# A change to a kernel

A Trainium2 kernel in raw Bass for eight cores. Each change is traced through the code before it is run; then its result is given, and at the end why.

## The inputs

From the reference program:

~~~python
kernel_name = 'mk_seq_postln_d1_jaxref_1024_c1c411'
~~~

The reference program's inputs, by name, type and shape, before any split over the cores:

~~~text
L0_attn_hidden_states: float32 [4, 4096, 1024]
L0_attn_Wq: float32 [256, 1024]
L0_attn_Wk: float32 [256, 1024]
L0_attn_Wv: float32 [1024, 1024]
L0_attn_Wo: float32 [1024, 1024]
L0_attn_gamma: float32 [16]
L0_attn_beta: float32 [16]
L0_ffn_Wp1: float32 [1024, 128]
L0_ffn_bp1: float32 [128]
L0_ffn_Wp2: float32 [128, 8]
L0_ffn_bp2: float32 [8]
L0_ffn_W1: float32 [8, 1024, 2048]
L0_ffn_b1: float32 [8, 2048]
L0_ffn_W2: float32 [8, 2048, 1024]
L0_ffn_b2: float32 [8, 1024]
L0_ffn_Wo: float32 [1024, 1024]
L0_ffn_bo: float32 [1024]
~~~

## The kernel

This version passes the check below. Parts that the changes do not touch are left out, as marked.

~~~python
import numpy as np
import concourse.bass as bass
import concourse.mybir as mybir
from concourse.bass_utils import run_bass_kernel_spmd
from contextlib import ExitStack
F32 = mybir.dt.float32
BF16 = mybir.dt.bfloat16
I32 = mybir.dt.int32
AF = mybir.ActivationFunctionType
ALU = mybir.AluOpType
AX = mybir.AxisListType
B, T, D = 4, 4096, 1024
H, FD, HD = 16, 16, 64
F = 2048
E = 8
NAV = 128
EPS_LN = 1e-5
EPS_Z = 1e-10
NO = 16
NX = 6
VW = 65
POS = [4 * ((c // 2) % 4) + 2 * (c // 8) + c % 2 for c in range(H)]
HEAD = [POS.index(p) for p in range(H)]
C_SC, C_ME, C_MO, C_M, C_OMM, C_EPS, C_EPS4 = 0, 1, 2, 3, 4, 5, 6
C_M8, C_GB, C_XL, C_WP2, C_BP1, C_BP2, C_B1, C_B2 = 8, 268, 300, 308, 316, 317, 325, 341
C_E8, C_ONE, C_N = 349, 357, 485
T_ORDER = [("kq", 0), ("qfT", 0), ("qfT", 1), ("kq", 1), ("rt", 0)]
for _i in range(NO):
    T_ORDER += [("kq", _i + 2)] if _i + 2 < NO else []
    T_ORDER += [("oT", _i)]
    T_ORDER += [("qfT", 2 * _i + 2)] if _i + 1 < NO else []
    T_ORDER += [("rt", {1: 2, 2: 4, 3: 6}[_i])] if _i in (1, 2, 3) else []
    T_ORDER += [("qfT", 2 * _i + 3)] if _i + 1 < NO else []
    T_ORDER += [("rt", {0: 1, 1: 3, 2: 5}[_i])] if _i in (0, 1, 2) else []
    T_ORDER += [("x1T", _i - 12)] if _i >= 12 else []
T_AT = {u: n for n, u in enumerate(T_ORDER)}
NT = len(T_ORDER)
def p_o(i, half):
    return half if i == 0 else 3 * i + 1 + half
def p_wo(i):
    return 3 * i + 6 if i < NO - 1 else 49
def p_out(i):
    return 50 + i
def g_h(st, ft):
    return 28 * st + ft
def g_x1T(st, tc):
    return 28 * st + 16 + tc
def g_r(st, dt):
    return 28 * st + (20 if st < 3 else 16) + dt
SEMS = ("iota setup cst wo wo2_0 wo2_1 qf_last one wkc wqc qk_ps v_ps st_ps sq var std cr v kf pre pre8 stot "
        "sfree qf8 eo eoz xlb t_ps t s_ps s p_ps p qf mask var1 std1 rstd1 x1 wp rt1 rt2 rt3 rt4 rt5 idx bias "
        "w2 g_ps g bo xb var2 std2 rstd2 y st0 st1 m0 wk0 wk1 wk2 wk3 wq0 wq1 wq2 wq3 wv0 wv1 wv2 wv3 "
        "x0 x1b x2 x3 x4 x5 xr0 xr1 xr2 w1").split()
def build_nc():
    nc = bass.Bass("TRN2", target_bir_lowering=False)
    d = {}
    for name, shape in [
        ("xo", [NO, 128, 1024]), ("xw", [NO, 128, 1024]), ("xres", [T // 2, D]), ("xl", [128, 8]),
        ("cmask", [1, 1]), ("wq", [128, 2048]), ("wk", [128, 2048]), ("wv", [128, 8192]), ("wo", [128, 8192]),
        ("gamma", [1, FD]), ("beta", [1, FD]),
        ("wp1", [128, 1024]), ("bp1", [128, 1]), ("wp2", [NAV, E]), ("bp2", [1, E]),
        ("W1", [E * 1024, F]), ("W2", [E * F, D]), ("b1", [E * 128, 16]), ("b2", [E * 128, 8]),
        ("wo2", [128, 8192]), ("bo", [1, D]),
    ]:
        d[name] = nc.dram_tensor(name, shape, F32, kind="ExternalInput").ap()
    out_h = nc.dram_tensor("out", [T // 2, D], F32, kind="ExternalOutput").ap()
    with ExitStack() as stack:
        en = stack.enter_context
        WP = en(nc.sbuf_tensor("wproj", [128, 18432], BF16))
        WO = en(nc.sbuf_tensor("wo_h", [128, 8192], BF16))
        VX = en(nc.sbuf_tensor("vx", [128, NO * 1040], BF16))
        XN = en(nc.sbuf_tensor("xn", [128, NO * 768], BF16))
        PRE = en(nc.sbuf_tensor("pre", [128, NO * 1300], BF16))
        FQ = en(nc.sbuf_tensor("feat", [128, 2 * 2176], BF16))
        QFT = en(nc.sbuf_tensor("qfT", [128, 2 * 2048], BF16))
        KQ = en(nc.sbuf_tensor("kq", [128, 2 * 896], BF16))
        ATT = en(nc.sbuf_tensor("att", [128, 2 * 2048], BF16))
        XR = en(nc.sbuf_tensor("xr", [128, 3 * 1024], F32))
        OSB = en(nc.sbuf_tensor("osb", [128, 2 * 1024], BF16))
        OT0 = en(nc.sbuf_tensor("oT", [128, 1024], BF16))
        X1T = en(nc.sbuf_tensor("x1T", [128, 4096], BF16))
        CF = en(nc.sbuf_tensor("cf", [128, C_N], F32))
        ident = en(nc.sbuf_tensor("ident", [128, 128], BF16))
        one = en(nc.sbuf_tensor("one", [128, 1], BF16))
        io = en(nc.sbuf_tensor("io", [128, 48], I32))
        tmp = en(nc.sbuf_tensor("tmp", [128, 64], F32))
        st = en(nc.sbuf_tensor("st", [128, 128], F32))
        rtf = en(nc.sbuf_tensor("rtf", [128, 256], F32))
        rtb = en(nc.sbuf_tensor("rtb", [128, 48], BF16))
        idx = en(nc.sbuf_tensor("idx", [128, 32], I32))
        p01 = en(nc.psum_tensor("p01", [128, 1024], F32))
        p23 = en(nc.psum_tensor("p23", [128, 1024], F32))
        p45 = en(nc.psum_tensor("p45", [128, 1024], F32))
        p67 = en(nc.psum_tensor("p67", [128, 1024], F32))
        s = {nm: en(nc.semaphore("s_" + nm)) for nm in SEMS}
        blk = en(nc.Block())
        wqk3 = WP[:, 0:4096].rearrange("p (k n) -> p k n", n=512)
# ... lines 98 to 100 left out
        HSB = WO
# ... lines 102 to 104 left out
        OT = [OT0[:], XN[:, 9728:10752]]
# ... lines 106 to 111 left out
        RT = XN[:, 8192:12288]
        kf = [FQ[:, 2176 * i:2176 * (i + 1)] for i in range(2)]
        XB = FQ[:, 0:4096].bitcast(F32)
        soth = QFT[:, 0:2600].bitcast(F32)
        YO = QFT[:, 0:4096].bitcast(F32)
# ... lines 117 to 120 left out
        WP1 = WP[:, 16384:18432].bitcast(F32)
        qfl8 = OSB[0:1, 0:128]
        xnl = OSB[0:1, 128:512]
        stf = X1T[:, 0:2600].bitcast(F32)
        STOT = X1T[:, 2600:3900]
        olast = OSB[0:1, 1024:2048]
        iod = X1T[:, 0:256].bitcast(I32)
        att = [ATT[:, 2048 * i:2048 * (i + 1)] for i in range(2)]
        BO = WP[:, 16384:18432].bitcast(F32)
# ... lines 130 to 143 left out
        gb = sb + tb
        xsem = [s[n] for n in ("x0", "x1b", "x2", "x3", "x4", "x5")]
        def stcol(pos):
            return p01[:, (pos // 7) * 512 + (pos % 7) * 65:][:, 0:65] if pos < 14 else sthi[:, (pos - 14) * 65:][:, 0:65]
        def window(a, off, dims):
            return bass.AP(a.tensor, a.offset + off, [[a.ap[0][0], a.ap[0][1]]] + dims)
        @blk.gpsimd
        def _(eng):
# ... lines 152 to 156 left out
            def load_x(ci):
                if ci >= NX:
                    eng.wait_ge(s["v_ps"], 2 * (ci - NX) + 2)
                src = d["xo"][ci] if ci < NO else d["xw"][ci - NO]
                eng.dma_start(xt[ci % NX], src).then_inc(xsem[ci % NX], 16)
            def own_rows(j):
                eng.wait_ge(s["pre"], j + 1)
                if j == 0:
                    eng.wait_ge(s["setup"], 1)
                eng.tensor_tensor(pre[j][:, 1040:1300], pre[j][:, 1040:1300], mask8, ALU.mult).then_inc(s["pre8"], 1)
# ... lines 167 to 179 left out
            def even_odd(i):
                x4 = xe[i % 2].rearrange("p (b a g f) -> p b a g f", a=2, g=8, f=16)
                q4 = xn[i][:, 0:256].rearrange("p (b g f) -> p b g f", g=8, f=16)
                if i >= 2:
                    eng.wait_ge(s["t_ps"], T_AT["kq", i - 2] + 1)
                if i == 0:
                    eng.wait_ge(s["kf"], 2 * NO)
                for a in range(2):
                    ins = eng.tensor_copy(x4[:, :, a, a::2, :], q4[:, :, a::2, :])
                ins.then_inc(s["eo"], 1)
            def masks(i, u0):
                for u in (u0, u0 + 1):
                    eng.wait_ge(s["s"], 4 * i + u + 1)
                    a4 = att[i % 2][:, 512 * u:512 * (u + 1)]
                    eng.affine_select(a4, a4, pattern=[[0, 4], [1, 128]], compare_op=ALU.is_ge, fill=0.0,
                                      base=0, channel_multiplier=-1).then_inc(s["mask"], 1)
            def load_w1(k):
                eng.indirect_dma_start(W1E[:, 2048 * k:2048 * (k + 1)], None, d["W1"],
                                       bass.IndirectOffsetOnAxis(ap=idx[:, k:k + 1], axis=0)).then_inc(s["w1"], 16)
            def load_w2(f):
                eng.wait_ge(s["p_ps"], p_o((2048 * (f + 1) - 1) // 2600, 1) + 1)
                eng.indirect_dma_start(W2E[:, 1024 * f:1024 * (f + 1)], None, d["W2"],
                                       bass.IndirectOffsetOnAxis(ap=idx[:, 8 + f:9 + f], axis=0)).then_inc(s["w2"], 16)
# ... lines 203 to 208 left out
            for i in range(NO):
# ... lines 210 to 222 left out
                    load_w1(2 * i - 7)
                if i in (9, 10, 11, 12):
                    for f in range(3 * (i - 9), 3 * (i - 9) + 3):
                        load_w2(f)
                if i == 13:
                    for f in range(12, 14):
                        load_w2(f)
                if i == 14:
                    for f in range(14, 16):
                        load_w2(f)
                    eng.wait_ge(s["t_ps"], T_AT["kq", 10] + 1)
                    eng.dma_start(WO2[:, 0:4096], d["wo2"][:, 0:4096]).then_inc(s["wo2_0"], 16)
                    eng.dma_start(WO2[:, 4096:8192], d["wo2"][:, 4096:8192]).then_inc(s["wo2_1"], 16)
            eng.wait_ge(s["bo"], 1)
            eng.wait_ge(s["t_ps"], T_AT["qfT", 2 * NO - 1] + 1)
            for i in range(NO):
                eng.wait_ge(s["x1"], i + 1)
                if i >= 2:
                    eng.wait_ge(s["var2"], i - 1)
                eng.tensor_tensor(XB[:, 1024 * (i % 2):1024 * (i % 2 + 1)], vx[i][:, 0:1024], BO,
                                  ALU.add).then_inc(s["xb"], 1)
        @blk.sync
        def _(eng):
            for j in range(4):
                eng.dma_start(wstage[0][:, 512 * j:512 * (j + 1)],
                              d["wk"][:, 512 * j:512 * (j + 1)]).then_inc(s["wk%d" % j], 16)
            for off, nm, n in ((C_GB, "gamma", 16), (C_GB + 16, "beta", 16), (C_M, "cmask", 1), (C_BP2, "bp2", 8)):
                eng.dma_start(CF[:, off:off + n], d[nm].broadcast_to([128, n])).then_inc(s["cst"], 16)
            for off, nm, n in ((C_XL, "xl", 8), (C_WP2, "wp2", 8), (C_BP1, "bp1", 1)):
                eng.dma_start(CF[:, off:off + n], d[nm]).then_inc(s["cst"], 16)
            for j in range(4):
                eng.dma_start(wstage[1][:, 512 * j:512 * (j + 1)],
                              d["wq"][:, 512 * j:512 * (j + 1)]).then_inc(s["wq%d" % j], 16)
            eng.wait_ge(s["v_ps"], 4 * NO)
            eng.dma_start(WP1, d["wp1"]).then_inc(s["wp"], 16)
            for i in range(NO):
                if i == 2:
                    eng.wait_ge(s["t_ps"], T_AT["rt", 0] + 1)
                if i == 6:
                    eng.wait_ge(s["t_ps"], T_AT["rt", 5] + 1)
                    eng.dma_start(BO, d["bo"].broadcast_to([128, D])).then_inc(s["m0"], 16)
                if i >= 3:
                    eng.wait_ge(s["x1"], i - 2)
                eng.dma_start(xr[i % 3], d["xres"][128 * i:128 * (i + 1), :]).then_inc(s["xr%d" % (i % 3)], 16)
            for i in range(NO):
                eng.wait_ge(s["y"], i + 1)
                eng.dma_start(out_h[128 * i:128 * (i + 1), :],
                              YO[:, 1024 * (i % 2):1024 * (i % 2 + 1)]).then_inc(s["st%d" % (i % 2)], 16)
            eng.wait_ge(s["st0"], 8 * 16)
            eng.wait_ge(s["st1"], 8 * 16)
        @blk.tensor
        def _(eng):
            def project(ci):
                x = xt[ci % NX]
                eng.wait_ge(xsem[ci % NX], 16 * (ci // NX + 1))
                if ci == 0:
                    eng.wait_ge(s["wkc"], 4)
                if ci == NO:
                    eng.wait_ge(s["wqc"], 4)
                if ci >= 2:
                    eng.wait_ge(s["cr"], ci - 1)
                c0 = 256 if ci < NO else 0
                for k in range(8):
                    ins = eng.matmul(qkb[ci % 2][:, c0:512], x[:, 128 * k:128 * (k + 1)], wqk3[:, k, c0:512],
                                     start=(k == 0), stop=(k == 7))
                ins.then_inc(s["qk_ps"], 1)
                for w in range(2):
                    n = 2 * ci + w
                    if n >= 3:
                        eng.wait_ge(s["v"], n - 2)
                    for k in range(8):
                        if n == 0 and k % 2 == 0:
                            eng.wait_ge(s["wv%d" % (k // 2)], 16)
                        ins = eng.matmul(vb[n % 3], x[:, 128 * k:128 * (k + 1)], wv3[:, k, 512 * w:512 * (w + 1)],
                                         start=(k == 0), stop=(k == 7))
                    ins.then_inc(s["v_ps"], 1)
            def state(ci):
                v = vx[ci % NO]
                f = kf[ci % 2]
                eng.wait_ge(s["kf"], ci + 1)
                eng.wait_ge(s["v"], 2 * ci + 2)
                if ci == 0:
                    eng.wait_ge(s["one"], 1)
                if ci >= NO:
                    eng.wait_ge(s["pre"], ci - NO + 1)
                for pos in range(H):
                    c = HEAD[pos]
                    eng.matmul(stcol(pos), f[:, 128 * c:128 * (c + 1)], v[:, VW * pos:VW * (pos + 1)],
                               start=(ci == 0 and pos in (0, 7, 14)), stop=False, skip_group_check=True)
# ... lines 312 to 326 left out
            state(2 * NO - 1)
            def tuse(name, i):
                n = T_AT[name, i]
                if n >= 2:
                    eng.wait_ge(s["t"], n - 1)
                return tb[n % 2]
            def kq(i):
                t = tuse("kq", i).bitcast(BF16)
                eng.wait_ge(s["qf8"], i + 1)
                eng.wait_ge(s["eo"], i + 1)
                for b in range(2):
                    eng.transpose(t[:, 128 * b:128 * (b + 1)], xn[i][:, 256 + 128 * b:384 + 128 * b], ident[:])
                for b in range(4):
                    eng.transpose(t[:, 256 + 128 * b:384 + 128 * b], xe[i % 2][:, 128 * b:128 * (b + 1)], ident[:])
                eng.transpose(t[:, 768:896], kf[i % 2][:, 2048:2176], ident[:]).then_inc(s["t_ps"], 1)
            def qfT(i, half):
                t = tuse("qfT", 2 * i + half).bitcast(BF16)
                eng.wait_ge(s["qf"], i + 1)
                for p in range(8):
                    c = HEAD[8 * half + p]
                    ins = eng.transpose(t[:, 128 * p:128 * (p + 1)], kf[i % 2][:, 128 * c:128 * (c + 1)], ident[:])
                ins.then_inc(s["t_ps"], 1)
            def scores(i, u):
                n = 4 * i + u
                if u == 0:
                    eng.wait_ge(s["t"], T_AT["kq", i] + 1)
                if n >= 2:
                    eng.wait_ge(s["s"], n - 1)
                for b in range(2):
                    ins = eng.matmul(sb[n % 2][:, 256 * b:256 * (b + 1)], kT[i % 2][32 * u:32 * (u + 1), 128 * b:128 * (b + 1)],
                                     qeo[i % 2][32 * u:32 * (u + 1), 256 * b:256 * (b + 1)], start=True, stop=True,
                                     skip_group_check=True, tile_position=(32 * u, 0))
                ins.then_inc(s["s_ps"], 1)
            def output(i, half):
                n = p_o(i, half)
                if n >= 2:
                    eng.wait_ge(s["p"], n - 1)
                else:
                    eng.wait_ge(s["sfree"], 1)
                eng.wait_ge(s["t"], T_AT["qfT", 2 * i + half] + 1)
                if half == 0:
                    eng.wait_ge(s["pre8"], i + 1)
                bank = pp[n % 2]
                for u in (2 * half, 2 * half + 1):
                    o = bank[:, 512 * (u % 2):512 * (u % 2) + 260]
                    for j in range(4):
                        pos = 4 * u + j
                        eng.matmul(o[:, 65 * j:65 * (j + 1)], QFT[:, 2048 * (i % 2) + 128 * pos:2048 * (i % 2) + 128 * (pos + 1)],
                                   pre[i][:, 65 * pos:65 * (pos + 1)], start=(j == 0), stop=False, skip_group_check=True)
                for u in (2 * half, 2 * half + 1):
                    o = bank[:, 512 * (u % 2):512 * (u % 2) + 260]
                    eng.matmul(o, qf8T[i % 2][32 * u:32 * (u + 1), :], pre[i][32 * u:32 * (u + 1), 1040:1300],
                               start=False, stop=False, skip_group_check=True, tile_position=(32 * u, 0))
                for u in (2 * half, 2 * half + 1):
                    o = bank[:, 512 * (u % 2):512 * (u % 2) + 260]
                    eng.wait_ge(s["mask"], 4 * i + u + 1)
                    for j in range(4):
                        pos = 4 * u + j
                        ins = eng.matmul(o[:, 65 * j:65 * (j + 1)], att[i % 2][:, 128 * pos - 0:128 * (pos + 1)],
                                         vx[i][:, 65 * pos:65 * (pos + 1)], start=False, stop=(j == 3), skip_group_check=True)
                ins.then_inc(s["p_ps"], 1)
            def oT(i):
                t = tuse("oT", i).bitcast(BF16)
                eng.wait_ge(s["p"], p_o(i, 1) + 1)
                for k in range(8):
                    ins = eng.transpose(t[:, 128 * k:128 * (k + 1)], OSB[:, 1024 * (i % 2) + 128 * k:1024 * (i % 2) + 128 * (k + 1)],
                                        ident[:])
                ins.then_inc(s["t_ps"], 1)
            def wo(i, w):
                n = p_wo(i)
                if w == 0:
                    eng.wait_ge(s["p"], n - 1)
                    eng.wait_ge(s["t"], T_AT["oT", i] + 1)
                for k in range(8):
                    ins = eng.matmul(pp[n % 2][:, 512 * w:512 * (w + 1)], OT[i % 2][:, 128 * k:128 * (k + 1)],
                                     WO[:, 1024 * k + 512 * w:1024 * k + 512 * (w + 1)], start=(k == 0), stop=(k == 7))
                if w == 1:
                    ins.then_inc(s["p_ps"], 1)
            def x1T(t, i):
                eng.wait_ge(s["x1"], i + 1)
                for k in range(8):
                    ins = eng.transpose(t[:, 128 * k:128 * (k + 1)], vx[i][:, 128 * k:128 * (k + 1)], ident[:])
                return ins
            def router(n):
                if n == 0:
                    t = tuse("rt", 0)
                    eng.wait_ge(s["qf_last"], 1)
                    for c in range(17):
                        src = qfl[:, 128 * c:128 * (c + 1)] if c < 16 else qfl8
                        ins = eng.matmul(t[:, c:c + 1], src, one[0:1, 0:1], start=True, stop=True)
                    ins.then_inc(s["t_ps"], 1)
                    return
                t = tuse("rt", n)
                if n == 1:
                    eng.wait_ge(s["p"], 4)
                    for k in range(8):
                        ins = eng.matmul(t[:, k:k + 1], olast[:, 128 * k:128 * (k + 1)], one[0:1, 0:1], start=True, stop=True)
                elif n == 2:
                    eng.wait_ge(s["t"], T_AT["rt", 1] + 1)
                    for m in range(8):
                        for k in range(8):
                            ins = eng.matmul(t[:, m:m + 1], WO[:, 1024 * k + 128 * m:1024 * k + 128 * (m + 1)],
                                             rtb[:, 32 + k:33 + k], start=(k == 0), stop=(k == 7))
                elif n == 3:
                    eng.wait_ge(s["rt1"], 1)
                    ins = eng.matmul(t[:, 0:1], onesf, rtf[:, 16:17], start=True, stop=True)
                elif n == 4:
                    eng.wait_ge(s["rt2"], 1)
                    ins = eng.matmul(t[:, 0:1], onesf, rtf[:, 34:35], start=True, stop=True)
                elif n == 5:
                    eng.wait_ge(s["rt3"], 1)
                    for k in range(8):
                        ins = eng.matmul(t[:, 0:1], WP1[:, 128 * k:128 * (k + 1)], rtf[:, 40 + k:41 + k],
                                         start=(k == 0), stop=(k == 7))
                else:
                    eng.wait_ge(s["t"], T_AT["rt", 5] + 1)
                    ins = eng.matmul(t[:, 0:8], rtf[:, 64:192], CF[:, C_WP2:C_WP2 + 8], start=True, stop=True)
                ins.then_inc(s["t_ps"], 1)
            def router_out(half):
                if half == 0:
                    eng.wait_ge(s["stot"], 1)
                    eng.wait_ge(s["t"], T_AT["rt", 0] + 1)
                eng.wait_ge(s["p"], half + 1)
                bank = pp[half]
                for u in (2 * half, 2 * half + 1):
                    o = bank[0:1, 512 * (u % 2):512 * (u % 2) + 260]
                    for j in range(4):
                        pos = 4 * u + j
                        c = HEAD[pos]
                        eng.matmul(o[:, 65 * j:65 * (j + 1)], rtb[:, 8 + c:9 + c], STOT[:, 65 * pos:65 * (pos + 1)],
                                   start=(j == 0), stop=False, skip_group_check=True)
                    ins = eng.matmul(o, rtb[32 * u:32 * (u + 1), 24:25], STOT[32 * u:32 * (u + 1), 1040:1300],
                                     start=False, stop=True, skip_group_check=True, tile_position=(32 * u, 0))
                ins.then_inc(s["p_ps"], 1)
            eng.wait_ge(s["v"], 4 * NO)
            eng.wait_ge(s["cr"], 2 * NO + 1)
            kq(0)
            scores(0, 0)
            scores(0, 1)
            qfT(0, 0)
            qfT(0, 1)
            scores(0, 2)
            scores(0, 3)
            kq(1)
            router(0)
            eng.wait_ge(s["wo"], 16)
            for i in range(NO):
                output(i, 0)
                output(i, 1)
                if i + 2 < NO:
                    kq(i + 2)
                if i + 1 < NO:
                    scores(i + 1, 0)
                    scores(i + 1, 1)
                if i == 0:
                    router_out(0)
                    router_out(1)
                else:
                    wo(i - 1, 0)
                oT(i)
                if i + 1 < NO:
                    qfT(i + 1, 0)
                    scores(i + 1, 2)
                    scores(i + 1, 3)
                if i in (1, 2, 3):
                    router(2 * i)
                if i > 0:
                    wo(i - 1, 1)
                if i + 1 < NO:
                    qfT(i + 1, 1)
                if i in (0, 1, 2):
                    router(2 * i + 1)
                if i >= 12:
                    x1T(tuse("x1T", i - 12).bitcast(BF16), i - 12).then_inc(s["t_ps"], 1)
            wo(NO - 1, 0)
            wo(NO - 1, 1)
            x1t3 = X1T[:].rearrange("p (k t) -> p k t", t=512)
            def guse(n):
                if n >= 4:
                    eng.wait_ge(s["g"], n - 3)
                return gb[n % 4]
            eng.wait_ge(s["t"], NT)
            eng.wait_ge(s["s"], 4 * NO)
            eng.wait_ge(s["w1"], 8 * 16)
            for sc in range(4):
                if sc > 0:
                    eng.wait_ge(s["g"], g_x1T(sc - 1, 3) + 1)
                for ft in range(16):
                    g = guse(g_h(sc, ft))
                    for k in range(8):
                        ins = eng.matmul(g, W1E[:, 2048 * k + 128 * ft:2048 * k + 128 * (ft + 1)], x1t3[:, k, :],
                                         start=(k == 0), stop=(k == 7))
                    ins.then_inc(s["g_ps"], 1)
                if sc < 3:
                    for tc in range(4):
                        g = guse(g_x1T(sc, tc))
                        x1T(g.bitcast(BF16), 4 * sc + 4 + tc).then_inc(s["g_ps"], 1)
                if sc == 0:
                    eng.wait_ge(s["w2"], 16 * 16)
                for dt in range(8):
                    g = guse(g_r(sc, dt))
                    for f in range(16):
                        if dt == 0:
                            eng.wait_ge(s["g"], g_h(sc, f) + 1)
# ... lines 531 to 533 left out
                for tc in range(4):
                    n = p_out(4 * sc + tc)
                    eng.wait_ge(s["p"], n - 1)
                    for w in range(2):
                        for k in range(8):
# ... lines 539 to 542 left out
                            ins = eng.matmul(pp[n % 2][:, 512 * w:512 * (w + 1)], RT[:, 512 * k + 128 * tc:512 * k + 128 * (tc + 1)],
                                             WO2[:, 1024 * k + 512 * w:1024 * k + 512 * (w + 1)], start=(k == 0), stop=(k == 7))
                    ins.then_inc(s["p_ps"], 1)
        @blk.scalar
        def _(eng):
            def project(ci):
# ... lines 549 to 553 left out
                for w in range(2):
# ... lines 555 to 558 left out
                    v3 = vx[ci % NO].rearrange("p (h c) -> p h c", c=VW)
                    eng.copy(v3[:, 8 * w:8 * (w + 1), 0:64],
                             vb[n % 3].rearrange("p (h c) -> p h c", c=64)).then_inc(s["v"], 1)
                eng.wait_ge(s["var"], ci + 1)
                eng.activation(tmp[:, c0 // 16:32], st[:, 32 + c0 // 16:64], AF.Sqrt, bias=CF[:, C_EPS:C_EPS + 1],
                               scale=1.0 / 16).then_inc(s["std"], 1)
            def prefix(j):
                eng.wait_ge(s["st_ps"], NO + j)
                lo = p01[:].rearrange("p (a n) -> p a n", n=512)[:, :, 0:455]
                if j == 0:
                    eng.copy(soth[:, 0:910].rearrange("p (a n) -> p a n", n=455), lo)
                    eng.copy(soth[:, 910:1300], sthi)
                    eng.drain()
                    eng.activation(lo, lo, AF.Identity, scale=CF[:, C_M:C_M + 1])
                    eng.activation(sthi, sthi, AF.Identity, scale=CF[:, C_M:C_M + 1])
                    eng.drain()
                sc = CF[:, C_SC:C_SC + 1]
                eng.activation(pre[j][:, 0:910].rearrange("p (a n) -> p a n", n=455), lo, AF.Identity, scale=sc)
                eng.activation(pre[j][:, 910:1300], sthi, AF.Identity, scale=sc).then_inc(s["pre"], 1)
            eng.wait_ge(s["setup"], 1)
            for ci in range(2 * NO):
                project(ci)
                if ci > NO:
                    prefix(ci - NO - 1)
            eng.wait_ge(s["qk_ps"], 2 * NO + 1)
            eng.activation(sqb[0:1, 0:256], qkb[0][0:1, 0:256], AF.Square).then_inc(s["sq"], 1)
            prefix(NO - 1)
            eng.wait_ge(s["var"], 2 * NO + 1)
            eng.activation(tmp[0:1, 0:16], st[0:1, 32:48], AF.Sqrt, bias=CF[0:1, C_EPS:C_EPS + 1],
                           scale=1.0 / 16).then_inc(s["std"], 1)
            def tuse(name, i):
                n = T_AT[name, i]
                eng.wait_ge(s["t_ps"], n + 1)
                return tb[n % 2]
            def kq(i):
                t = tuse("kq", i).bitcast(BF16)
                if i >= 2:
                    eng.wait_ge(s["p_ps"], p_o(i - 2, 1) + 1)
                eng.copy(KQ[:, 896 * (i % 2):896 * (i % 2 + 1)], t[:, 0:896]).then_inc(s["t"], 1)
            def qfT(i, half):
                t = tuse("qfT", 2 * i + half).bitcast(BF16)
                if i == 0:
                    eng.wait_ge(s["sfree"], 1)
                if i >= 2:
                    eng.wait_ge(s["p_ps"], p_o(i - 2, half) + 1)
                eng.copy(QFT[:, 2048 * (i % 2) + 1024 * half:2048 * (i % 2) + 1024 * (half + 1)], t).then_inc(s["t"], 1)
            def scores(i, u):
                n = 4 * i + u
                eng.wait_ge(s["s_ps"], n + 1)
                if i >= 2:
                    eng.wait_ge(s["p_ps"], p_o(i - 2, u // 2) + 1)
                eng.activation(att[i % 2][:, 512 * u:512 * (u + 1)], sb[n % 2], AF.Square, scale=0.25).then_inc(s["s"], 1)
            def oT(i):
                t = tuse("oT", i).bitcast(BF16)
                if i >= 2:
                    eng.wait_ge(s["p_ps"], p_wo(i - 2) + 1)
                eng.copy(OT[i % 2], t).then_inc(s["t"], 1)
            def x1T(t, tc):
                return eng.copy(X1T[:].rearrange("p (k t) -> p k t", t=512)[:, :, 128 * tc:128 * (tc + 1)],
                                t.rearrange("p (k t) -> p k t", t=128))
            def std1(i):
                eng.wait_ge(s["var1"], i + 1)
                o = 8 * (i % 2)
                eng.activation(st[:, o + 2:o + 3], st[:, o + 1:o + 2], AF.Sqrt, bias=CF[:, C_EPS:C_EPS + 1],
                               scale=1.0).then_inc(s["std1"], 1)
            def norm1(i):
                o = 8 * (i % 2)
                eng.wait_ge(s["rstd1"], i + 1)
                eng.activation(vx[i][:, 0:1024], xr[i % 3], AF.Identity, bias=st[:, o + 4:o + 5],
                               scale=st[:, o + 3:o + 4]).then_inc(s["x1"], 1)
            def router(n):
                t = tuse("rt", n)
                if n == 0:
                    eng.copy(rtb[:, 8:25], t[:, 0:17]).then_inc(s["t"], 1)
                elif n == 1:
                    eng.copy(rtb[:, 32:40], t[:, 0:8]).then_inc(s["t"], 1)
                elif n == 2:
                    eng.copy(rtf[:, 0:8], t[:, 0:8]).then_inc(s["t"], 1)
                elif n == 3:
                    eng.activation(rtf[:, 17:18], t[:, 0:1], AF.Copy, bias=0.0, scale=1.0 / D).then_inc(s["t"], 1)
                elif n == 4:
                    eng.activation(rtf[:, 35:36], t[:, 0:1], AF.Sqrt, bias=CF[:, C_EPS:C_EPS + 1],
                                   scale=1.0 / D).then_inc(s["t"], 1)
                elif n == 5:
                    eng.activation(rtf[:, 64:192], t[:, 0:1].broadcast_to([128, 128]), AF.Gelu,
                                   bias=CF[:, C_BP1:C_BP1 + 1]).then_inc(s["t"], 1)
                else:
                    eng.copy(rtf[:, 200:208], t[:, 0:8]).then_inc(s["t"], 1)
            kq(0)
            scores(0, 0)
            scores(0, 1)
            qfT(0, 0)
            qfT(0, 1)
            scores(0, 2)
            scores(0, 3)
            kq(1)
            router(0)
            for i in range(NO):
                if i + 2 < NO:
                    kq(i + 2)
                if i + 1 < NO:
                    scores(i + 1, 0)
                    scores(i + 1, 1)
                if i >= 3:
                    norm1(i - 3)
                oT(i)
                if i + 1 < NO:
                    qfT(i + 1, 0)
                    scores(i + 1, 2)
                    scores(i + 1, 3)
                if i >= 2:
                    std1(i - 2)
                if i in (1, 2, 3):
                    router(2 * i)
                if i + 1 < NO:
                    qfT(i + 1, 1)
                if i in (0, 1, 2):
                    router(2 * i + 1)
                if i >= 12:
                    x1T(tuse("x1T", i - 12).bitcast(BF16), i - 12).then_inc(s["t"], 1)
            norm1(NO - 3)
            def gwait(n):
                eng.wait_ge(s["g_ps"], n + 1)
                return gb[n % 4]
            eng.wait_ge(s["bias"], 32)
            for sc in range(4):
                for ft in range(16):
                    g = gwait(g_h(sc, ft))
                    if sc == 0 and ft == 0:
                        eng.wait_ge(s["p_ps"], p_wo(NO - 1) + 1)
                    eng.activation(HSB[:, 512 * ft:512 * (ft + 1)], g, AF.Gelu,
                                   bias=CF[:, C_B1 + ft:C_B1 + ft + 1]).then_inc(s["g"], 1)
                    if sc == 0 and ft == 3:
                        std1(NO - 2)
                        std1(NO - 1)
                        norm1(NO - 2)
                        norm1(NO - 1)
                if sc < 3:
                    for tc in range(4):
                        x1T(gwait(g_x1T(sc, tc)).bitcast(BF16), tc).then_inc(s["g"], 1)
                for dt in range(8):
                    g = gwait(g_r(sc, dt))
                    eng.activation(RT[:, 512 * dt:512 * (dt + 1)], g, AF.Identity,
                                   bias=CF[:, C_B2 + dt:C_B2 + dt + 1]).then_inc(s["g"], 1)
                for n in range(4 * sc - 1 if sc > 0 else 0, 4 * sc + 3 if sc < 3 else NO):
                    o = 8 * (n % 2)
                    eng.wait_ge(s["var2"], n + 1)
                    eng.activation(st[:, o + 2:o + 3], st[:, o + 1:o + 2], AF.Sqrt, bias=CF[:, C_EPS4:C_EPS4 + 1],
                                   scale=1.0).then_inc(s["std2"], 1)
                    if n >= 2:
# ... lines 709 to 713 left out
        def _(eng):
            eng.wait_ge(s["iota"], 1)
            eng.tensor_scalar(ident[:], iod, 0, None, ALU.is_equal)
            eng.memset(one[:], 1.0)
            eng.memset(onesf, 1.0)
# ... lines 719 to 740 left out
            def center(src, c0, j, done):
                w3 = src[:, 512 * j:512 * (j + 1)].rearrange("p (g f) -> p g f", f=16)
                eng.reduce_sum(st[:, 96:128].unsqueeze(2), w3, axis=AX.X)
                eng.drain()
                eng.tensor_scalar(st[:, 64:96], st[:, 96:128], 1.0 / 16, None, ALU.mult)
                eng.drain()
                eng.tensor_tensor(wqk3[:, 2 * j:2 * j + 2, c0:c0 + 256].rearrange("p k (h f) -> p k h f", f=16),
                                  w3.rearrange("p (k h) f -> p k h f", k=2),
                                  st[:, 64:96].rearrange("p (k h) -> p k h", k=2).unsqueeze(3).broadcast_to([128, 2, 16, 16]),
                                  ALU.subtract).then_inc(done, 1)
# ... lines 751 to 756 left out
            def var(ci, P, c0, c1):
                g0, g1 = c0 // 16, c1 // 16
                eng.wait_ge(s["sq"], ci + 1)
                if ci >= 1:
                    eng.wait_ge(s["std"], ci)
                eng.reduce_sum(st[0:P, 32 + g0:32 + g1].unsqueeze(2),
                               sqb[0:P, c0:c1].rearrange("p (g f) -> p g f", f=16), axis=AX.X).then_inc(s["var"], 1)
# ... lines 764 to 778 left out
            def shift(dst, P, c0, c1):
                eng.tensor_tensor(dst, cgb[0:P, c0:c1].rearrange("p (g f) -> p g f", f=16),
                                  bet[0:P].unsqueeze(1).broadcast_to([P, 16, 16]), ALU.add)
            def wrap(x):
                x3 = x.rearrange("p (g f) -> p g f", f=24)
                eng.drain()
                eng.tensor_copy(x3[:, :, 16:24], x3[:, :, 0:8])
                eng.drain()
            def small_features(dst8, x):
                for b in range(2):
                    ins = eng.tensor_tensor(window(dst8, 16 * b, [[32, 4], [8, 2], [1, 8]]),
                                            window(x, 192 * b, [[48, 4], [24, 2], [1, 8]]),
                                            window(x, 192 * b + 8, [[48, 4], [24, 2], [1, 8]]), ALU.mult)
                return ins
            def main_features(dst, x):
                return eng.tensor_tensor(dst.rearrange("p (h d i) -> p h d i", d=8, i=16),
                                         window(x, 0, [[24, 16], [0, 8], [1, 16]]),
                                         window(x, 0, [[24, 16], [1, 8], [1, 16]]), ALU.mult)
            def key_features(ci):
                k3 = kx[ci % 2].rearrange("p (g f) -> p g f", f=24)[:, :, 0:16]
                shift(k3, 128, 256, 512)
                if ci >= NO:
                    shift(xn[ci - NO][:, 0:256].rearrange("p (g f) -> p g f", f=16), 128, 0, 256)
                wrap(kx[ci % 2])
                if ci >= NO:
                    eng.tensor_copy(xn[ci - NO][:, 256:512].rearrange("p (g f) -> p g f", f=16), k3)
                if ci >= 2:
                    eng.wait_ge(s["st_ps"], ci - 1)
                small_features(kf[ci % 2][:, 2048:2176], kx[ci % 2])
                main_features(kf[ci % 2][:, 0:2048], kx[ci % 2]).then_inc(s["kf"], 1)
# ... lines 809 to 818 left out
            def query_small(i):
                if i >= 2:
                    eng.wait_ge(s["t_ps"], T_AT["kq", i - 2] + 1)
                eng.tensor_copy(qx[i % 2].rearrange("p (g f) -> p g f", f=24)[:, :, 0:16],
                                xn[i][:, 0:256].rearrange("p (g f) -> p g f", f=16))
                wrap(qx[i % 2])
                small_features(kf[i % 2][:, 2048:2176], qx[i % 2]).then_inc(s["qf8"], 1)
            def query_features(i):
                if i >= 2:
                    eng.wait_ge(s["t_ps"], T_AT["qfT", 2 * (i - 2) + 1] + 1)
                main_features(kf[i % 2][:, 0:2048], qx[i % 2]).then_inc(s["qf"], 1)
            eng.wait_ge(s["st_ps"], 2 * NO - 1)
# ... lines 831 to 853 left out
            def divide(bank, P, dst, n):
                o4 = bank[0:P].rearrange("p (a n) -> p a n", n=512)[:, :, 0:260].rearrange("p a (j c) -> p a j c", c=65)
                z4 = tmp[0:P, 0:8].rearrange("p (a j) -> p a j", j=4).unsqueeze(3)
                r4 = tmp[0:P, 8:16].rearrange("p (a j) -> p a j", j=4).unsqueeze(3)
                eng.wait_ge(s["p_ps"], n + 1)
                eng.tensor_scalar(z4, o4[:, :, :, 64:65], EPS_Z, None, ALU.add)
                eng.drain()
                eng.reciprocal(r4, z4)
                eng.drain()
                eng.tensor_tensor(dst.rearrange("p (a j c) -> p a j c", j=4, c=64), o4[:, :, :, 0:64],
                                  r4.broadcast_to([P, 2, 4, 64]), ALU.mult).then_inc(s["p"], 1)
                eng.drain()
            def residual(i):
                n = p_wo(i)
                y = xr[i % 3]
                eng.wait_ge(s["p_ps"], n + 1)
                eng.wait_ge(s["xr%d" % (i % 3)], 16 * (i // 3 + 1))
                eng.tensor_tensor(y, y, pp[n % 2][:], ALU.add).then_inc(s["p"], 1)
            def var1(i):
                o = 8 * (i % 2)
                y = xr[i % 3]
                eng.bn_stats(st[:, 16:22], y[:, 0:512])
                eng.bn_stats(st[:, 22:28], y[:, 512:1024])
                eng.drain()
                if i >= 2:
                    eng.wait_ge(s["x1"], i - 1)
                eng.bn_aggr(st[:, o:o + 2], st[:, 16:28]).then_inc(s["var1"], 1)
            def rstd1(i):
                o = 8 * (i % 2)
                eng.wait_ge(s["std1"], i + 1)
                eng.reciprocal(st[:, o + 3:o + 4], st[:, o + 2:o + 3])
                eng.drain()
                eng.scalar_tensor_tensor(st[:, o + 4:o + 5], st[:, o:o + 1], -1.0, st[:, o + 3:o + 4],
                                         ALU.mult, ALU.mult).then_inc(s["rstd1"], 1)
            def router(n):
                if n == 2:
                    eng.wait_ge(s["t"], T_AT["rt", 2] + 1)
                    eng.tensor_tensor(rtf[:, 8:16], rtf[:, 0:8], CF[:, C_XL:C_XL + 8], ALU.add)
                    eng.drain()
                    eng.reduce_sum(rtf[:, 16:17], rtf[:, 8:16], axis=AX.X).then_inc(s["rt1"], 1)
                elif n == 3:
                    eng.wait_ge(s["t"], T_AT["rt", 3] + 1)
                    eng.tensor_scalar(rtf[:, 18:26], rtf[:, 8:16], rtf[:, 17:18], None, ALU.subtract)
                    eng.drain()
                    eng.tensor_tensor(rtf[:, 26:34], rtf[:, 18:26], rtf[:, 18:26], ALU.mult)
                    eng.drain()
                    eng.reduce_sum(rtf[:, 34:35], rtf[:, 26:34], axis=AX.X).then_inc(s["rt2"], 1)
                elif n == 4:
                    eng.wait_ge(s["t"], T_AT["rt", 4] + 1)
                    eng.wait_ge(s["wp"], 16)
                    eng.reciprocal(rtf[:, 36:37], rtf[:, 35:36])
                    eng.drain()
                    eng.tensor_scalar(rtf[:, 40:48], rtf[:, 18:26], rtf[:, 36:37], None, ALU.mult).then_inc(s["rt3"], 1)
                else:
                    eng.wait_ge(s["t"], T_AT["rt", 6] + 1)
                    eng.tensor_tensor(rtf[:, 208:216], rtf[:, 200:208], CF[:, C_BP2:C_BP2 + 8], ALU.add)
                    eng.drain()
                    eng.tensor_reduce(rtf[:, 216:217], rtf[:, 208:216], axis=AX.X, op=ALU.max)
                    eng.drain()
                    eng.tensor_scalar(rtf[:, 224:232], rtf[:, 208:216], rtf[:, 216:217], None, ALU.is_ge)
                    eng.drain()
                    eng.scalar_tensor_tensor(rtf[:, 232:240], rtf[:, 224:232], -8.0, CF[:, C_E8:C_E8 + 8], ALU.mult, ALU.add)
                    eng.drain()
                    eng.tensor_reduce(rtf[:, 217:218], rtf[:, 232:240], axis=AX.X, op=ALU.min)
                    eng.drain()
                    eng.tensor_scalar(rtf[:, 218:219], rtf[:, 217:218], 1024.0, None, ALU.mult)
                    eng.tensor_scalar(rtf[:, 219:220], rtf[:, 217:218], 2048.0, None, ALU.mult)
                    eng.tensor_scalar(rtf[:, 220:221], rtf[:, 217:218], 128.0, None, ALU.mult)
                    eng.drain()
                    eng.tensor_scalar(idx[:, 0:8], io[:, 16:24], rtf[:, 218:219], None, ALU.add)
                    eng.tensor_scalar(idx[:, 8:24], io[:, 24:40], rtf[:, 219:220], None, ALU.add)
                    eng.tensor_scalar(idx[:, 24:25], io[:, 0:1], rtf[:, 220:221], None, ALU.add)
                    eng.drain().then_inc(s["idx"], 1)
            for i in range(NO):
                if i >= 2:
                    residual(i - 2)
                for half in range(2):
                    divide(pp[p_o(i, half) % 2], 128, OSB[:, 1024 * (i % 2) + 512 * half:1024 * (i % 2) + 512 * (half + 1)],
                           p_o(i, half))
                if i == 0:
                    divide(pp[0], 1, olast[:, 0:512], 2)
                    divide(pp[1], 1, olast[:, 512:1024], 3)
                if i >= 3:
                    rstd1(i - 3)
                if i + 2 < NO:
                    query_features(i + 2)
                if i == 10:
                    eng.wait_ge(s["m0"], 16)
                    eng.tensor_scalar(BO, BO, 0.15, None, ALU.mult).then_inc(s["bo"], 1)
                if i == 2:
                    router(3)
                if i >= 2:
                    var1(i - 2)
                if i in (1, 2, 3):
                    router(2 * i)
                if i + 3 < NO:
                    query_small(i + 3)
            rstd1(NO - 3)
            for i in (NO - 2, NO - 1):
                residual(i)
                eng.drain()
                var1(i)
            rstd1(NO - 2)
            rstd1(NO - 1)
            def rstd2(n):
                o = 8 * (n % 2)
                eng.wait_ge(s["std2"], n + 1)
                eng.reciprocal(st[:, o + 3:o + 4], st[:, o + 2:o + 3])
                eng.drain()
                eng.scalar_tensor_tensor(st[:, o + 4:o + 5], st[:, o:o + 1], -1.0, st[:, o + 3:o + 4],
                                         ALU.mult, ALU.mult).then_inc(s["rstd2"], 1)
            for i in range(NO):
                o = 8 * (i % 2)
                y = xr[i % 3]
                n = p_out(i)
                if i == 0:
                    eng.wait_ge(s["x1"], NO)
                elif i % 4 == 0:
                    rstd2(i - 1)
                if i >= 3:
                    eng.wait_ge(s["y"], i - 2)
                eng.wait_ge(s["p_ps"], n + 1)
                eng.wait_ge(s["xb"], i + 1)
                eng.scalar_tensor_tensor(y, pp[n % 2][:], 0.15, XB[:, 1024 * (i % 2):1024 * (i % 2 + 1)],
# ... lines 978 to 988 left out
_NC_CACHE = []
def kernel(**inputs):
    X = np.asarray(inputs["L0_attn_hidden_states"], dtype=np.float32)
# ... lines 992 to 1007 left out
    def rows(w):
        return np.ascontiguousarray(w.reshape(8, 128, -1).transpose(1, 0, 2).reshape(128, -1))
# ... lines 1010 to 1021 left out
    def chunks(x):
        return np.ascontiguousarray(x.reshape(NO, 128, 8, 128).transpose(0, 3, 2, 1).reshape(NO, 128, 1024))
# ... lines 1024 to 1045 left out
~~~

## The check

Each version is built for the chip and then run in the instruction-level simulator with its race detector on. The run must end, and the outputs must be finite and agree with the reference within bounds. A version can fail by a data race, a semaphore race, a deadlock, NaN or inf, wrong values, a read of memory that it has not written, or a refusal by the build. The simulator fills memory that was never written with NaN and refuses most reads of bytes that still belong to an earlier tile.

## Change 1, to the kernel above

~~~diff
--- before.py
+++ after.py
@@ -27,7 +27,6 @@
 T_ORDER = [("kq", 0), ("qfT", 0), ("qfT", 1), ("kq", 1), ("rt", 0)]
 for _i in range(NO):
     T_ORDER += [("kq", _i + 2)] if _i + 2 < NO else []
-    T_ORDER += [("oT", _i)]
     T_ORDER += [("qfT", 2 * _i + 2)] if _i + 1 < NO else []
     T_ORDER += [("rt", {1: 2, 2: 4, 3: 6}[_i])] if _i in (1, 2, 3) else []
     T_ORDER += [("qfT", 2 * _i + 3)] if _i + 1 < NO else []
@@ -50,7 +49,7 @@
 SEMS = ("iota setup cst wo wo2_0 wo2_1 qf_last one wkc wqc qk_ps v_ps st_ps sq var std cr v kf pre pre8 stot "
         "sfree qf8 eo eoz xlb t_ps t s_ps s p_ps p qf mask var1 std1 rstd1 x1 wp rt1 rt2 rt3 rt4 rt5 idx bias "
         "w2 g_ps g bo xb var2 std2 rstd2 y st0 st1 m0 wk0 wk1 wk2 wk3 wq0 wq1 wq2 wq3 wv0 wv1 wv2 wv3 "
-        "x0 x1b x2 x3 x4 x5 xr0 xr1 xr2 w1").split()
+        "x0 x1b x2 x3 x4 x5 xr0 xr1 xr2 w1 oT").split()
 def build_nc():
     nc = bass.Bass("TRN2", target_bir_lowering=False)
     d = {}
@@ -264,6 +263,11 @@
                 if i >= 3:
                     eng.wait_ge(s["x1"], i - 2)
                 eng.dma_start(xr[i % 3], d["xres"][128 * i:128 * (i + 1), :]).then_inc(s["xr%d" % (i % 3)], 16)
+                eng.wait_ge(s["p"], p_o(i, 1) + 1)
+                if i >= 2:
+                    eng.wait_ge(s["p_ps"], p_wo(i - 2) + 1)
+                eng.dma_start_transpose(OT[i % 2].rearrange("p (k t) -> p k t", t=128),
+                                        OSB[:, 1024 * (i % 2):1024 * (i % 2 + 1)]).then_inc(s["oT"], 16)
             for i in range(NO):
                 eng.wait_ge(s["y"], i + 1)
                 eng.dma_start(out_h[128 * i:128 * (i + 1), :],
@@ -385,18 +389,11 @@
                         ins = eng.matmul(o[:, 65 * j:65 * (j + 1)], att[i % 2][:, 128 * pos - 0:128 * (pos + 1)],
                                          vx[i][:, 65 * pos:65 * (pos + 1)], start=False, stop=(j == 3), skip_group_check=True)
                 ins.then_inc(s["p_ps"], 1)
-            def oT(i):
-                t = tuse("oT", i).bitcast(BF16)
-                eng.wait_ge(s["p"], p_o(i, 1) + 1)
-                for k in range(8):
-                    ins = eng.transpose(t[:, 128 * k:128 * (k + 1)], OSB[:, 1024 * (i % 2) + 128 * k:1024 * (i % 2) + 128 * (k + 1)],
-                                        ident[:])
-                ins.then_inc(s["t_ps"], 1)
             def wo(i, w):
                 n = p_wo(i)
                 if w == 0:
                     eng.wait_ge(s["p"], n - 1)
-                    eng.wait_ge(s["t"], T_AT["oT", i] + 1)
+                    eng.wait_ge(s["oT"], 16 * (i + 1))
                 for k in range(8):
                     ins = eng.matmul(pp[n % 2][:, 512 * w:512 * (w + 1)], OT[i % 2][:, 128 * k:128 * (k + 1)],
                                      WO[:, 1024 * k + 512 * w:1024 * k + 512 * (w + 1)], start=(k == 0), stop=(k == 7))
@@ -483,7 +480,6 @@
                     router_out(1)
                 else:
                     wo(i - 1, 0)
-                oT(i)
                 if i + 1 < NO:
                     qfT(i + 1, 0)
                     scores(i + 1, 2)
@@ -608,11 +604,6 @@
                 if i >= 2:
                     eng.wait_ge(s["p_ps"], p_o(i - 2, u // 2) + 1)
                 eng.activation(att[i % 2][:, 512 * u:512 * (u + 1)], sb[n % 2], AF.Square, scale=0.25).then_inc(s["s"], 1)
-            def oT(i):
-                t = tuse("oT", i).bitcast(BF16)
-                if i >= 2:
-                    eng.wait_ge(s["p_ps"], p_wo(i - 2) + 1)
-                eng.copy(OT[i % 2], t).then_inc(s["t"], 1)
             def x1T(t, tc):
                 return eng.copy(X1T[:].rearrange("p (k t) -> p k t", t=512)[:, :, 128 * tc:128 * (tc + 1)],
                                 t.rearrange("p (k t) -> p k t", t=128))
@@ -661,7 +652,6 @@
                     scores(i + 1, 1)
                 if i >= 3:
                     norm1(i - 3)
-                oT(i)
                 if i + 1 < NO:
                     qfT(i + 1, 0)
                     scores(i + 1, 2)
@@ -927,6 +917,8 @@
             for i in range(NO):
                 if i >= 2:
                     residual(i - 2)
+                if i >= 2:
+                    eng.wait_ge(s["oT"], 16 * (i - 1))
                 for half in range(2):
                     divide(pp[p_o(i, half) % 2], 128, OSB[:, 1024 * (i % 2) + 512 * half:1024 * (i % 2) + 512 * (half + 1)],
                            p_o(i, half))
~~~

### Trace

**Step 1. The diff, hunk by hunk.**
- `T_ORDER` loses `("oT", _i)`: 16 entries go, so `T_AT`, `NT` and the parities `tb[n % 2]` move.
- `SEMS` gains `oT`.
- The sync loop gains, per `i`, a wait on `p`, for `i >= 2` a wait on `p_ps`, and `dma_start_transpose` from an `OSB` half into `OT[i % 2]`, +16 on `oT`.
- Tensor: `oT(i)` and its call go; `wo(i, 0)` waits `oT >= 16 * (i + 1)`.
- Scalar: `oT(i)` (copy PSUM to `OT`) and its call go.
- Vector: from `i = 2` a wait `oT >= 16 * (i - 1)` before `divide`.

**Step 2. Do the T counts still agree?**
The new order is kq0, qfT0, qfT1, kq1, rt0 (0 to 4), then for `_i = 0`: kq2 (5), qfT2 (6), qfT3 (7), rt1 (8). For `_i = 1`: kq3 (9), qfT4 (10), rt2 (11), qfT5 (12), rt3 (13). The tensor queue in trip 1 issues `kq(3)`, `qfT(2, 0)`, `router(2)`, `qfT(2, 1)`, `router(3)`, and scalar evacuates in that order. Trip 12 gives kq14, both qfT halves, then x1T0 on both engines; trip 15 has only x1T3.

Bank reuse rests on `eng.wait_ge(s["t"], n - 1)`, meaning use n-2 is drained, whatever the parity. The final `wait_ge(s["t"], NT)` uses the shortened list. Printed users of `T_AT` name only kq, qfT, rt and x1T. Left-out gpsimd and vector lines cannot be checked for `T_AT["oT", ...]`.

**Step 3. Is the new operand legal?**
The source is `OSB[:, 1024 * (i % 2):...]`, bf16 [128, 1024]; the destination is `OT[i % 2]` as [128, 8, 128], in SBUF. Required result: element (p, k, t) = OSB(t, 128k + p), which the eight former PE transposes produced. The issuer is sync, an HWDGE queue. The Trainium skill's DMA page asks for a 2-byte dtype, an SBUF destination, partitions a multiple of 16 and 32-byte alignment. Here: bf16, SBUF, 128 partitions, offsets 0 and 2048 bytes in `OSB`, 0 in `OT0`, and 19456 bytes (a multiple of 32) in `XN`. Those conditions are met. How the builder treats the 3-D output form is unknown and is left out of the verdict. All printed transposes sit on one queue, so the two-stream warning does not arise from printed lines.

**Step 4. Is `OSB` written before it is read, and free before rewriting?**
`p_o` gives 0, 1 for i = 0; router outputs take 2, 3; then 4, 5 for i = 1; `p_wo(0)` = 6; then 7, 8 for i = 2. Sync waits `p >= 2`, `p >= 6`, `p >= 9`, and for i = 15 `p >= 48`. `p` is incremented by vector alone, in order, so each value names the second divide of its trip. The read is covered.

For reuse, trip 2 rewrites half 0 after `oT >= 16`, trip 3 rewrites half 1 after `oT >= 32`, and trip 15 waits 224, meant as transposes 0 to 13. The intent is right if the count identifies those transposes. `olast` shares half 1: `divide` of trip 1 waits `p_ps >= 5`, which the tensor queue reaches after `router(1)` has read it.

**Step 5. Is `OT` free before the DMA writes it?**
For `i >= 2` sync waits `p_ps >= p_wo(i - 2) + 1`: 7 for i = 2, 10 for i = 3, 46 for i = 15. MATMULs complete in order, so `wo(i - 2)` has finished reading. `RT` overlaps `OT[1]`, but scalar writes `RT` only after FFN matmuls queued behind `wo(15)`. Any earlier tenant of `XN[:, 9728:10752]` would be in left-out lines.

**Step 6. Can the sync queue block the loop that feeds it?**
Transpose i sits behind the xr load with `x1 >= i - 2`. At i = 3 that is norm1(0), which scalar issues in trip 3 after `rstd1(0)`; that follows residual(1) and divides 7+3 and 8+3 in vector's trip 3. These need wo(1) and transpose 1, both earlier. At i = 15, `x1 >= 13` needs norm1(12), issued in scalar's trip 15, with needs no later than transpose 13. The tensor queue's `wo(i - 1, 0)` needs transpose i-1, whose norm1(i-4) belongs to the previous trip. The guards at i = 2 (`rt`, 0) and i = 6 (`rt`, 5) name routers long issued. There is no cycle.

**Step 7. Does one semaphore `oT` suffice?**
The question is whether transpose 1 can be in flight while transpose 0 is unfinished. Sync issues transpose 0 after `p >= 2`, then the xr[1] load, then waits `p >= 6`, then issues transpose 1. Reaching `p = 6` takes divides 4 and 5, hence `output(1, 0)` and `output(1, 1)`, which the tensor queue issues before `wo(0, 0)`, the first waiter on `oT`. Vector's first `oT` wait is in trip 2. So nothing on the path to transpose 1 waits for transpose 0.

The tensor queue waits `oT >= 16` in `wo(0, 0)`. That count can be built from increments of transposes 0 and 1 together. The Trainium skill's DMA page says completion is not FIFO per issuing engine, that a DMA's increments come from engines finishing independently, and that two in-flight DMAs sharing one semaphore can satisfy a wait before the earlier has landed. Being on one queue does not by itself order two DMAs' increments of one semaphore.

**Step 8. Does a later trip close it?**
Transpose 2 waits `p >= 9` and `p_ps >= 7`. The path includes wo(0) and vector's `oT >= 16`, nominally transpose 0, but not transpose 1: `wo(1)` is n = 9, after `output(2)`. So transposes 1 and 2 overlap while `oT >= 32` is pending in `wo(1, 0)`. At the end, transpose 15 waits `p_ps >= 46`, wo(13), while transpose 14 may be open for `oT >= 240`. Only the last wait, 256, is a full total.

Elsewhere the printed kernel gives overlapping transfers separate counters: `xr0` to `xr2`, `wk0` to `wk3`, `st0`/`st1`. Single counters such as `w1` and `w2` are awaited only at their totals.

**Step 9. Weighing.**
Counts, slots, reuse and progress hold apart from `oT`. The first fault expected is the wait `oT >= 16` in `wo(0, 0)`, which increments of transposes 0 and 1 can both meet; it stands on every schedule as a missing order. A stale `OT` read would follow from it. A build refusal of the 3-D transpose output is a lesser possibility. The forecast is a semaphore race.

Verdict before the run: it fails with a semaphore race (chance of passing: 14 in 100).

### Result

The version failed with a semaphore race.

~~~text
SemaphoreRace: SP (I-468) increments semaphore 181:s_oT from 16 to 32 and is not ordered after PE (I-2461)'s wait for it >= 16, which can be met by SP (I-465) (incremented it to 16) and also by this update: on hardware the wait may pass after either.
~~~

## Trying a fix

Step 7 found this fault and step 8 its repetition. `I-465` is transpose 0, `I-468` transpose 1, and `I-2461` the tensor wait in `wo(0, 0)`. A repair must give neighbouring transposes separate counters; two suffice, since transpose i already waits for `wo(i - 2)`.

~~~diff
--- before.py
+++ after.py
@@ -50,5 +50,5 @@
         "sfree qf8 eo eoz xlb t_ps t s_ps s p_ps p qf mask var1 std1 rstd1 x1 wp rt1 rt2 rt3 rt4 rt5 idx bias "
         "w2 g_ps g bo xb var2 std2 rstd2 y st0 st1 m0 wk0 wk1 wk2 wk3 wq0 wq1 wq2 wq3 wv0 wv1 wv2 wv3 "
-        "x0 x1b x2 x3 x4 x5 xr0 xr1 xr2 w1 oT").split()
+        "x0 x1b x2 x3 x4 x5 xr0 xr1 xr2 w1 oT0 oT1").split()
 def build_nc():
     nc = bass.Bass("TRN2", target_bir_lowering=False)
@@ -268,5 +268,5 @@
                     eng.wait_ge(s["p_ps"], p_wo(i - 2) + 1)
                 eng.dma_start_transpose(OT[i % 2].rearrange("p (k t) -> p k t", t=128),
-                                        OSB[:, 1024 * (i % 2):1024 * (i % 2 + 1)]).then_inc(s["oT"], 16)
+                                        OSB[:, 1024 * (i % 2):1024 * (i % 2 + 1)]).then_inc(s["oT%d" % (i % 2)], 16)
             for i in range(NO):
                 eng.wait_ge(s["y"], i + 1)
@@ -394,5 +394,5 @@
                 if w == 0:
                     eng.wait_ge(s["p"], n - 1)
-                    eng.wait_ge(s["oT"], 16 * (i + 1))
+                    eng.wait_ge(s["oT%d" % (i % 2)], 16 * (i // 2 + 1))
                 for k in range(8):
                     ins = eng.matmul(pp[n % 2][:, 512 * w:512 * (w + 1)], OT[i % 2][:, 128 * k:128 * (k + 1)],
@@ -919,5 +919,5 @@
                     residual(i - 2)
                 if i >= 2:
-                    eng.wait_ge(s["oT"], 16 * (i - 1))
+                    eng.wait_ge(s["oT%d" % (i % 2)], 16 * (i // 2))
                 for half in range(2):
                     divide(pp[p_o(i, half) % 2], 128, OSB[:, 1024 * (i % 2) + 512 * half:1024 * (i % 2) + 512 * (half + 1)],
~~~

Transpose i + 2 follows the end of `wo(i)`, so its increment comes after the tensor wait for transpose i. It also follows the divides of trip i + 2, hence the vector wait `16 * (i // 2)`, which gives 16, 16, 32 for trips 2, 3, 4. One more semaphore is used. The remaining risks are the block order of the 3-D transpose output and an earlier tenant of `OT[1]` in left-out lines; both look smaller than the chance of a pass. Chance of passing: 80 in 100.

The patched version passed the check.

The run confirms that two counters clear the report; the patched version was not run on a chip. The patch cures the fault and gives up nothing: neighbouring transposes may still overlap. "A repair must give neighbouring transposes separate counters" is too strong: a sync wait for transpose i before transpose i + 1 would also order the increments, at the cost of that overlap. No other printed place needs mending.

## Why change 1 failed

The message reports that transpose 1's increment of `oT` is ordered neither after the wait for 16 in `wo(0, 0)` nor after transpose 0's increment, which that wait counts. Either order would have made it safe. The Trainium skill's DMA page gives the hazard behind it: two in-flight DMAs on one semaphore can satisfy a wait before the earlier has landed. Before the change, scalar made each copy into `OT` and raised `t` itself, in its own order. By that page a chip could be harmed: `wo(0, 0)` could read a partly written `OT[0]` (not run).

The trace in hindsight. The forecast was right, and step 7 decided it: "nothing on the path to transpose 1 waits for transpose 0". The overlap of transposes 1 and 2 in step 8 is sound in the code, though the message names only the first pair. The refusal left open in steps 3 and 9 is settled for the build: the patched version keeps the same transpose operands and passes. The stale read of step 9 is a consequence, and the patched version orders it away. Steps 2 and 5 left `T_AT` users and any earlier `XN` tenant to omitted lines; the pass shows no fault there.

To carry over. When several DMAs increment one semaphore, check for each wait below the total that every increment it does not count is ordered after the wait or after the increments that it counts. If one is ordered after neither, add that order or separate the counters, and make the same check on each new counter.
